# A change to a kernel

A Trainium2 kernel in raw Bass. Each change is traced through the code before it is run; then its result is given, and at the end why.

## The inputs

The reference program's inputs, by name, type and shape:

~~~text
x: float32 [32, 512, 640]
ctx_2048: float32 [32, 77, 1024]
L0_xattn_to_q_w: float32 [640, 640]
L0_xattn_to_k_w: float32 [1024, 640]
L0_xattn_to_v_w: float32 [1024, 640]
L0_xattn_to_k_object_w: float32 [1024, 640]
L0_xattn_to_v_object_w: float32 [1024, 640]
L0_xattn_to_k_others_w: float32 [1024, 640]
L0_xattn_to_v_others_w: float32 [1024, 640]
L0_xattn_to_k_ip_w: float32 [1024, 640]
L0_xattn_to_v_ip_w: float32 [1024, 640]
L0_xattn_to_out_w: float32 [640, 640]
L0_xattn_to_out_b: float32 [640]
~~~

## The kernel

This version passes the check below. Parts that the changes do not touch are left out, as marked.

~~~python
import concourse.bass as bass
from concourse import mybir
from contextlib import ExitStack
F32, F32R = mybir.dt.float32, mybir.dt.float32r
ALU = mybir.AluOpType
ACT = mybir.ActivationFunctionType
AX = mybir.AxisListType
B, S, C = 32, 512, 640
N_TXT, CA = 77, 1024
HD = 32
P = 128
CC = C // P
KC = CA // P
QT = S // P
HG = P // HD
GK = HG * N_TXT
SCALE = HD ** -0.5
TOK = B * N_TXT
HALF = C // 2
DMA = 16
TB = 256
BLOCKS = -(-TOK // TB)
LAST = TOK - (BLOCKS - 1) * TB
HEAD = 2
PAIRS = (BLOCKS - 1 - HEAD) // 2
TAIL = range(HEAD + 2 * PAIRS, BLOCKS)
WSLOTS = 8
CSLOTS = 4
CTILES = TB // P
def orders(*steps):
    return [[(word[0], int(word[1:] or 0)) for word in step.split()] for step in steps]
TENSOR = orders("P0 P1 S0 S1 Q0 Q1 P2 P3 S2 Q2 S3 Q3 Q4 V O0",
                "S0 S1 P0 P1 O1 S2 S3 P2 P3 Q0 Q1 Q2 Q3 Q4 V O2",
                "S0 S1 P0 P1 O3 S2 S3 P2 P3 Q0 Q1 Q2 Q3 Q4 V O4",
                "S0 S1 P0 P1 O5 S2 S3 P2 P3 Q0 Q1 Q2 X0 Q3 Q4 V X1 O6",
                "S0 S1 X2 P0 P1 Q0 X3 Q1 S2 X4 S3 P2 P3 Q2 Q3 Q4 V O7")
TENSOR_FIRST = orders("S0 S1 Q0 Q1 Q2 S2 S3 Q3 Q4",
                      "S0 S1 P0 P1 Q0 Q1 S2 Q2 S3 P2 P3 Q3 Q4 V",
                      "S0 S1 P0 P1 Q0 Q1 S2 Q2 S3 P2 P3 Q3 Q4 V",
                      "S0 S1 P0 P1 Q0 Q1 S2 Q2 S3 P2 P3 X0 Q3 Q4 V X1",
                      "S0 S1 X2 P0 P1 Q0 X3 Q1 S2 X4 S3 P2 P3 Q2 Q3 Q4 V")
SCALAR = orders("S0 S1 S2 Q V S3",
                "S0 S1 S2 S3 Q V",
                "S0 S1 S2 S3 Q V",
                "S0 S1 S2 S3 X0 Q V X1",
                "S0 X2 S1 X3 X4 S2 S3 Q V")
VECTOR = orders("P0 M0 M1 P1 R0 P2 R1 P3 M2 M3 R2 Q V R3 O0",
                "M0 M1 P0 P1 R0 R1 O1 M2 M3 P2 P3 R2 R3 Q V O2",
                "M0 M1 P0 P1 R0 R1 O3 M2 M3 P2 P3 R2 R3 Q V O4",
                "M0 M1 P0 P1 R0 R1 O5 M2 M3 P2 P3 R2 R3 X0 Q V X1 O6",
                "M0 M1 P0 P1 X2 R0 R1 M2 X3 X4 M3 P2 P3 R2 R3 Q V O7")
FILL = [item for step in TENSOR for item in step if item[0] in "OX"]
HALVES = 2 * QT
assert sorted(FILL) == [("O", k) for k in range(HALVES)] + [("X", c) for c in range(CC)]
CREDIT = 16
def tokens_of(j):
    return LAST if isinstance(j, int) and j == BLOCKS - 1 else TB
# ... lines 58 to 65 left out
def cross_attention(nc, x, ctx, wq, wk, wv, wo, bias, out):
    k_scratch = nc.dram_tensor("k_scratch", (2, C, TOK), F32, kind="Internal").ap()
    v_scratch = nc.dram_tensor("v_scratch", (TOK, C), F32, kind="Internal").ap()
    with ExitStack() as stack:
        def sbuf(name, shape, dtype=F32):
            return stack.enter_context(nc.sbuf_tensor(name, shape, dtype))
# ... lines 72 to 77 left out
        x_loaded = [stack.enter_context(nc.semaphore(f"x_loaded{i}")) for i in range(2)]
# ... lines 79 to 81 left out
def project_context(nc, ctx, wq, wk, wv, wo, kept, k_scratch, v_scratch, x_v, x_loaded):
    with ExitStack() as stack:
        def sbuf(name, shape, dtype=F32):
            return stack.enter_context(nc.sbuf_tensor(name, shape, dtype))
        def sem(name):
            return stack.enter_context(nc.semaphore(name))
        ident = kept["ident"]
# ... lines 89 to 93 left out
        k_out = sbuf("k_out", [P, 2, 2, TB])
        v_out = sbuf("v_out", [P, 2, HALF])
        bank = [stack.enter_context(nc.psum_tensor(f"p1_bank{i}", [P, 512], F32)) for i in range(6)]
        t_bank, k_bank, v_bank = bank[0:2], bank[2:4], bank[4:6]
# ... lines 98 to 102 left out
        k_done, k_high, k_split = sem("k_done"), sem("k_high"), sem("k_split")
# ... lines 104 to 108 left out
        WK_CHUNKS, WKV_CHUNKS = KC, 2 * KC
        def splits_at(j, m):
            if not isinstance(j, int) or j >= HEAD:
                return range(0)
            n0, n1 = [(WK_CHUNKS, WKV_CHUNKS), (WKV_CHUNKS, len(chunks))][j]
            each = -(-(n1 - n0) // CC)
            return range(n0 + m * each, min(n0 + (m + 1) * each, n1))
        TU = KC // 2
        VU = CTILES * 2
        def tiles_of(tokens):
            return [(t0, min(P, tokens - t0)) for t0 in range(0, tokens, P)]
        def v_units(tokens):
            return [(t0, rows, hf) for t0, rows in tiles_of(tokens) for hf in range(2)]
        block = stack.enter_context(nc.Block())
        @block.sync
        def _(sp):
            def load_block(j, parity):
                for i, (t0, rows) in enumerate(tiles_of(tokens_of(j))):
                    slot = parity * CTILES + i
                    if not isinstance(j, int) or j >= 2:
                        sp.wait_ge(t_done, TU * (j - 1))
                    sp.dma_start(ctx_raw[0:rows, slot, :], ctx[bass.ds(j * TB + t0, rows), :])\
                      .then_inc(c_loaded[slot], DMA)
            load_block(0, 0)
            for n, (dram, _, k) in enumerate(chunks):
                if n >= WSLOTS:
                    sp.wait_ge(w_split, n - WSLOTS + 1)
                sp.dma_start(stage[:, n % WSLOTS, :], dram[k * P:(k + 1) * P, :]).then_inc(w_loaded[n % WSLOTS], DMA)
                if n == KC - 1:
                    load_block(1, 1)
                if n == 2 * KC + 1:
                    load_block(2, 0)
            load_block(3, 1)
            sp.wait_ge(w_split, len(chunks))
            for b in range(2):
                sp.dma_start(kept["x_raw"][:, b, :, :], x_v[b]).then_inc(x_loaded[b], DMA)
            with sp.Fori(0, PAIRS - 1) as i:
                for half in range(2):
                    load_block(2 * i + (4 + half), half)
            for j in TAIL:
                load_block(j, j % 2)
        @block.gpsimd
        def _(pool):
            nc.gpsimd.memset(ident[:, :], 0.0).then_inc(id_zero, 1)
            pool.wait_ge(id_zero, 1)
            nc.gpsimd.affine_select(out=ident[:, :], in_=ident[:, :], compare_op=ALU.not_equal, fill=1.0,
                                    base=0, pattern=[[-1, P]], channel_multiplier=1).then_inc(id_ready, 1)
            def store(j, parity):
                tokens = tokens_of(j)
                for m in range(CC):
                    slot = (parity * CC + m) % 2
                    pool.wait_ge(k_split, CC * j + m + 1)
                    pool.dma_start(k_scratch[:, m * P:(m + 1) * P, bass.ds(j * TB, tokens)].rearrange("s p t -> p s t"),
                                   k_out[:, slot, :, 0:tokens]).then_inc(k_stored[slot], DMA)
                for u, (t0, rows, hf) in enumerate(v_units(tokens)):
                    pool.wait_ge(v_copied, VU * j + u + 1)
                    pool.dma_start(v_scratch[bass.ds(j * TB + t0, rows), hf * HALF:(hf + 1) * HALF],
                                   v_out[0:rows, u % 2, :]).then_inc(v_stored[u % 2], DMA)
            blocks(pool, store)
            for i in range(2):
                pool.wait_ge(k_stored[i], DMA * (CC * BLOCKS // 2))
                pool.wait_ge(v_stored[i], DMA * (VU * BLOCKS // 2))
        @block.scalar
        def _(act):
            def split_weights(which):
                for n in which:
                    _, dst, k = chunks[n]
                    act.wait_ge(w_loaded[n % WSLOTS], DMA * (n // WSLOTS + 1))
                    nc.scalar.activation(dst[:, 0, k, :], stage[:, n % WSLOTS, :], ACT.Copy).then_inc(w_high, 1)
            def context_high(j, parity, u):
                tokens = tokens_of(j)
                if not isinstance(j, int) or j >= 2:
                    act.wait_ge(v_done, VU * (j - 1))
                act.wait_ge(t_done, TU * j + u + 1)
                nc.scalar.activation(ctx_t[parity][:, 0, 2 * u:2 * u + 2, 0:tokens],
                                     t_bank[u % 2][:, 0:2 * tokens].rearrange("p (k t) -> p k t", k=2),
                                     ACT.Copy).then_inc(t_high, 1)
            def keys_high(j, parity, m):
                slot, tokens = (parity * CC + m) % 2, tokens_of(j)
                act.wait_ge(k_done, CC * j + m + 1)
                if not (isinstance(j, int) and CC * j + m < 2):
                    act.wait_ge(k_stored[slot], DMA // 2 * (CC * j + m - slot))
                nc.scalar.activation(k_out[:, slot, 0, 0:tokens].bitcast(F32R), k_bank[slot][:, 0:tokens],
                                     ACT.Copy).then_inc(k_high, 1)
            def values(j):
                for u, (_, rows, _) in enumerate(v_units(tokens_of(j))):
                    act.wait_ge(v_done, VU * j + u + 1)
                    if not (isinstance(j, int) and j == 0 and u < 2):
                        act.wait_ge(v_stored[u % 2], DMA * (VU // 2 * j + u // 2))
                    nc.scalar.activation(v_out[0:rows, u % 2, :], v_bank[u % 2][0:rows, 0:HALF],
                                         ACT.Copy).then_inc(v_copied, 1)
            for u in range(TU):
                context_high(0, 0, u)
            split_weights(range(WK_CHUNKS))
            def body(j, parity):
                for m in range(CC):
                    keys_high(j, parity, m)
                    if m < TU and not (isinstance(j, int) and j == BLOCKS - 1):
                        context_high(j + 1, 1 - parity, m)
                    split_weights(splits_at(j, m))
                values(j)
            blocks(act, body)
        @block.vector
        def _(dve):
            def split_weights(which):
                for n in which:
                    _, dst, k = chunks[n]
                    dve.wait_ge(w_high, n + 1)
                    nc.vector.tensor_tensor(dst[:, 1, k, :], stage[:, n % WSLOTS, :], dst[:, 0, k, :].bitcast(F32),
                                            ALU.subtract).then_inc(w_split, 1)
            def context_low(j, parity, u):
                tokens = tokens_of(j)
                dve.wait_ge(t_high, TU * j + u + 1)
                nc.vector.tensor_tensor(ctx_t[parity][:, 1, 2 * u:2 * u + 2, 0:tokens],
                                        t_bank[u % 2][:, 0:2 * tokens].rearrange("p (k t) -> p k t", k=2),
                                        ctx_t[parity][:, 0, 2 * u:2 * u + 2, 0:tokens].bitcast(F32),
                                        ALU.subtract).then_inc(t_split, 1)
            def keys_low(j, parity, m):
                slot, tokens = (parity * CC + m) % 2, tokens_of(j)
                dve.wait_ge(k_high, CC * j + m + 1)
                nc.vector.tensor_tensor(k_out[:, slot, 1, 0:tokens], k_bank[slot][:, 0:tokens],
                                        k_out[:, slot, 0, 0:tokens], ALU.subtract).then_inc(k_split, 1)
            for u in range(TU):
                context_low(0, 0, u)
            split_weights(range(WK_CHUNKS))
            def body(j, parity):
                for m in range(CC):
                    keys_low(j, parity, m)
                    if m < TU and not (isinstance(j, int) and j == BLOCKS - 1):
                        context_low(j + 1, 1 - parity, m)
                    split_weights(splits_at(j, m))
            blocks(dve, body)
        @block.tensor
        def _(pe):
            def transposes(j, parity, u):
                tokens = tokens_of(j)
# ... lines 245 to 287 left out
            def body(j, parity):
                for m in range(CC):
                    keys(j, parity, m)
                    if m < TU and not (isinstance(j, int) and j == BLOCKS - 1):
                        transposes(j + 1, 1 - parity, m)
                values(j, parity)
            blocks(pe, body)
def attend(nc, x_v, bias, out, kept, k_scratch, v_scratch, x_loaded):
    with ExitStack() as stack:
        def sbuf(name, shape, dtype=F32):
            return stack.enter_context(nc.sbuf_tensor(name, shape, dtype))
        def sem(name):
            return stack.enter_context(nc.semaphore(name))
        ident, x_raw, wq_s, wo_s = kept["ident"], kept["x_raw"], kept["wq"], kept["wo"]
# ... lines 302 to 304 left out
        q_t = [sbuf(f"q_t{i}", [P, 2, S], F32R) for i in range(2)]
        k_diag = sbuf("k_diag", [P, 2, CC, GK], F32R)
        v_sb = sbuf("v_sb", [N_TXT, CC, P])
        probs = [sbuf(f"probs{i}", [P, QT, HG, N_TXT]) for i in range(2)]
        probs_t = sbuf("probs_t", [N_TXT, HG, S])
        negmax = sbuf("negmax", [P, 2, QT, HG])
        sums = sbuf("sums", [P, 2, QT, HG])
        rsum = sbuf("rsum", [P, 2, QT, HG])
        o_t = [sbuf(f"o_t{i}", [P, 2, CC, S], F32R) for i in range(2)]
        bank = [stack.enter_context(nc.psum_tensor(f"p2_bank{i}", [P, 512], F32)) for i in range(8)]
        s_bank, pt_bank, q_bank, pv_bank, fill_bank = bank[0:2], bank[2:4], bank[4], bank[5], bank[6:8]
        bias_loaded, diag_zero = sem("bias_loaded"), sem("diag_zero")
        k_loaded = [sem(f"k_loaded{i}") for i in range(CC)]
        v_loaded = [sem(f"v_loaded{i}") for i in range(CC)]
        s_done, max_ready, exp_done = sem("s_done"), sem("max_ready"), sem("exp_done")
        rsum_ready, probs_ready = sem("rsum_ready"), sem("probs_ready")
        pt_done, pt_copied, pv_done = sem("pt_done"), sem("pt_copied"), sem("pv_done")
        q_done, q_high, q_ready = sem("q_done"), sem("q_high"), sem("q_ready")
        ot_high, ot_ready = sem("ot_high"), sem("ot_ready")
        xt_done, xt_high, xt_ready = sem("xt_done"), sem("xt_high"), sem("xt_ready")
        out_done, out_added = sem("out_done"), sem("out_added")
        x_bias_ready = sem("x_bias_ready")
        out_stored = [sem(f"out_stored{i}") for i in range(2)]
        out_v = out.rearrange("b (t p) c -> b t p c", p=P)
        TILES = CC * QT
        def batches(eng, body):
            body(0, 0, True, False)
            with eng.Fori(0, (B - 2) // 2) as i:
                for half in range(2):
                    body(2 * i + (1 + half), (1 + half) % 2, False, False)
            body(B - 1, (B - 1) % 2, False, True)
        def steps(order, b, parity, first, last):
            for g in range(CC):
                for kind, k in order[g]:
                    left_out = (kind == "O" and first or kind == "X" and last
                                or kind in "PV" and first and g == 0
                                or kind == "Q" and last and g == CC - 1)
                    if not left_out:
                        yield g, (parity + g) % 2, kind, k
        def before(b, g):
            return (b, g - 1) if g > 0 else (b - 1, CC - 1)
        def after(b, g):
            return (b, g + 1) if g < CC - 1 else (b + 1, 0)
        start_banks = [*fill_bank, *pt_bank, pv_bank]
        def fill_bank_of(kind, k, parity):
            return fill_bank[(parity + FILL.index((kind, k))) % 2]
        block = stack.enter_context(nc.Block())
        @block.sync
        def _(sp):
            def load_x(b, parity):
                sp.dma_start(x_raw[:, parity, :, :], x_v[b]).then_inc(x_loaded[parity], DMA)
            def load_k(b, g):
                for h in range(HG):
                    r = g * P + h * HD
                    sp.dma_start(k_diag[h * HD:(h + 1) * HD, :, g, h * N_TXT:(h + 1) * N_TXT].bitcast(F32),
                                 k_scratch[:, r:r + HD, bass.ds(b * N_TXT, N_TXT)].rearrange("s p t -> p s t"))\
                      .then_inc(k_loaded[g], DMA)
            def load_v(b, g):
                sp.dma_start(v_sb[:, g, :], v_scratch[bass.ds(b * N_TXT, N_TXT), g * P:(g + 1) * P])\
                  .then_inc(v_loaded[g], DMA)
            def store_out(b, parity, t):
                sp.wait_ge(out_added, HALVES * b + 2 * t + 2 + CREDIT)
                sp.dma_start(out_v[b][t], x_bias[:, parity, t, :]).then_inc(out_stored[parity], DMA)
            sp.dma_start(bias_all[:, :], bias.rearrange("(a n) -> a n", a=1).broadcast_to([P, C]))\
              .then_inc(bias_loaded, DMA)
            for g in range(CC):
                sp.wait_ge(diag_zero, g + 1)
                load_k(0, g)
                load_v(0, g)
            def body(b, parity, first, last):
                n = CC * b
                for g in range(CC):
                    for kind, k in TENSOR[g]:
                        if kind == "O" and k % 2 == 1 and not first:
                            store_out(b - 1, 1 - parity, k // 2)
                    if not last:
                        if not (first and g == 0):
                            sp.wait_ge(pv_done, n + g)
                            if g == 0:
                                load_v(b, CC - 1)
                            else:
                                load_v(b + 1, g - 1)
                        sp.wait_ge(s_done, TILES * b + QT * (g + 1))
                        load_k(b + 1, g)
                    elif g == 0:
                        sp.wait_ge(pv_done, n)
                        load_v(b, CC - 1)
                    if g == 2 and not (isinstance(b, int) and b + 2 >= B):
                        sp.wait_ge(x_bias_ready, QT * (b + 1))
                        load_x(b + 2, parity)
            body(0, 0, True, False)
            with sp.Fori(0, (B - 4) // 2) as i:
                for half in range(2):
                    body(2 * i + (1 + half), (1 + half) % 2, False, False)
            for b in (B - 3, B - 2, B - 1):
                body(b, b % 2, False, b == B - 1)
            for t in range(QT):
                store_out(B - 1, (B - 1) % 2, t)
            for i in range(2):
                sp.wait_ge(out_stored[i], DMA * QT * B // 2 + CREDIT)
        @block.gpsimd
        def _(pool):
            for g in range(CC):
                nc.gpsimd.memset(k_diag[:, :, g, :].bitcast(F32), 0.0).then_inc(diag_zero, 1)
            pool.sem_inc(out_stored[0], CREDIT)
            pool.sem_inc(out_stored[1], CREDIT)
            pool.wait_ge(bias_loaded, DMA)
            def add_bias(b, parity, t):
                pool.wait_ge(x_loaded[parity], DMA // 2 * (b - parity) + DMA)
                pool.wait_ge(out_stored[parity], DMA * QT // 2 * (b - parity) + CREDIT)
                nc.gpsimd.tensor_tensor(x_bias[:, parity, t, :], x_raw[:, parity, t, :], bias_all[:, :],
                                        ALU.add).then_inc(x_bias_ready, 1)
            def normalise(b, g, slot, t):
                pool.wait_ge(rsum_ready, TILES * b + QT * g + t + 1)
                nc.gpsimd.tensor_tensor(probs[slot][:, t, :, :], probs[slot][:, t, :, :],
                                        rsum[:, slot, t, :].unsqueeze(2).to_broadcast([P, HG, N_TXT]),
                                        ALU.mult).then_inc(probs_ready, 1)
            def body(b, parity, first, last):
                for g in range(CC):
                    slot = (parity + g) % 2
                    for t in range(QT):
                        normalise(b, g, slot, t)
                        if g == 1:
                            add_bias(b, parity, t)
            batches(pool, body)
        @block.scalar
        def _(act):
            def exps(b, g, slot, t):
                act.wait_ge(max_ready, TILES * b + QT * g + t + 1)
                if not (isinstance(b, int) and CC * b + g < 2):
                    act.wait_ge(pt_done, HG * (CC * b + g - 1))
                for h in range(HG):
                    last = nc.scalar.activation(probs[slot][:, t, h, :], s_bank[t % 2][:, h * N_TXT:(h + 1) * N_TXT],
                                                ACT.Exp, bias=negmax[:, slot, t, h:h + 1],
                                                accum_out=sums[:, slot, t, h:h + 1])
                last.then_inc(exp_done, 1)
            def q_high_part(n, slot):
                act.wait_ge(q_done, n + 1)
                nc.scalar.activation(q_t[slot][:, 0, :], q_bank[:, :], ACT.Copy, scale=SCALE).then_inc(q_high, 1)
            def ot_high_part(b, g, parity):
                act.wait_ge(pv_done, CC * b + g + 1)
                nc.scalar.activation(o_t[parity][:, 0, g, :], pv_bank[:, :], ACT.Copy).then_inc(ot_high, 1)
            def xt_high_part(b, c, from_bank):
                act.wait_ge(xt_done, CC * b + c + 1)
                nc.scalar.activation(x_t[:, 0, c, :], from_bank[:, :], ACT.Copy).then_inc(xt_high, 1)
            for c in range(CC):
                xt_high_part(0, c, start_banks[c])
            q_high_part(0, 0)
            def body(b, parity, first, last):
                for g, slot, kind, k in steps(SCALAR, b, parity, first, last):
                    if kind == "S":
                        exps(b, g, slot, k)
                    elif kind == "Q":
                        q_high_part(CC * b + g + 1, 1 - slot)
                    elif kind == "V":
                        ot_high_part(*before(b, g), parity if g > 0 else 1 - parity)
                    elif kind == "X":
                        xt_high_part(b + 1, k, fill_bank_of(kind, k, parity))
            batches(act, body)
            ot_high_part(B - 1, CC - 1, (B - 1) % 2)
        @block.vector
        def _(dve):
            def maxima(b, g, slot, t):
                dve.wait_ge(s_done, TILES * b + QT * g + t + 1)
                nc.vector.tensor_reduce(negmax[:, slot, t, :],
                                        s_bank[t % 2][:, 0:GK].rearrange("p (h k) -> p h k", k=N_TXT),
                                        AX.X, ALU.max, negate=True).then_inc(max_ready, 1)
            def reciprocals(b, g, slot, t):
                dve.wait_ge(exp_done, TILES * b + QT * g + t + 1)
                nc.vector.reciprocal(rsum[:, slot, t, :], sums[:, slot, t, :]).then_inc(rsum_ready, 1)
            def copy_probs_t(n, h):
                dve.wait_ge(pt_done, HG * n + h + 1)
                if not (isinstance(n, int) and n == 0):
                    dve.wait_ge(pv_done, n)
                nc.vector.tensor_copy(probs_t[:, h, :], pt_bank[h % 2][0:N_TXT, :]).then_inc(pt_copied, 1)
            def q_low_part(n, slot):
                dve.wait_ge(q_high, n + 1)
                nc.vector.scalar_tensor_tensor(out=q_t[slot][:, 1, :], in0=q_bank[:, :], scalar=SCALE,
                                               in1=q_t[slot][:, 0, :].bitcast(F32), op0=ALU.mult,
                                               op1=ALU.subtract).then_inc(q_ready, 1)
            def ot_low_part(b, g, parity):
                dve.wait_ge(ot_high, CC * b + g + 1)
                nc.vector.tensor_tensor(o_t[parity][:, 1, g, :], pv_bank[:, :], o_t[parity][:, 0, g, :].bitcast(F32),
                                        ALU.subtract).then_inc(ot_ready, 1)
            def xt_low_part(b, c, from_bank):
                dve.wait_ge(xt_high, CC * b + c + 1)
                nc.vector.tensor_tensor(x_t[:, 1, c, :], from_bank[:, :], x_t[:, 0, c, :].bitcast(F32),
                                        ALU.subtract).then_inc(xt_ready, 1)
            def add_output(b, k, parity, from_bank):
                t, hf = k // 2, k % 2
                dve.wait_ge(out_done, HALVES * b + k + 1)
                dve.wait_ge(x_bias_ready, QT * b + t + 1)
                tile = x_bias[:, parity, t, hf * HALF:(hf + 1) * HALF]
                nc.vector.tensor_tensor(tile, from_bank[:, 0:HALF], tile, ALU.add).then_inc(out_added, 1)
            dve.sem_inc(out_added, CREDIT)
            for c in range(CC):
                xt_low_part(0, c, start_banks[c])
            q_low_part(0, 0)
            def body(b, parity, first, last):
                for g, slot, kind, k in steps(VECTOR, b, parity, first, last):
                    if kind == "M":
                        maxima(b, g, slot, k)
                    elif kind == "R":
                        reciprocals(b, g, slot, k)
                    elif kind == "P":
                        copy_probs_t(CC * b + g - 1, k)
                    elif kind == "Q":
                        q_low_part(CC * b + g + 1, 1 - slot)
                    elif kind == "V":
                        ot_low_part(*before(b, g), parity if g > 0 else 1 - parity)
                    elif kind == "X":
                        xt_low_part(b + 1, k, fill_bank_of(kind, k, parity))
                    elif kind == "O":
                        add_output(b - 1, k, 1 - parity, fill_bank_of(kind, k, parity))
            batches(dve, body)
            for h in range(HG):
                copy_probs_t(CC * B - 1, h)
            ot_low_part(B - 1, CC - 1, (B - 1) % 2)
            for k in range(HALVES):
                add_output(B - 1, k, (B - 1) % 2, fill_bank[k % 2])
        @block.tensor
        def _(pe):
            PASSES = ((0, 0), (1, 0), (0, 1))
            def transpose_x(b, c, parity, to_bank):
                if c == 0:
                    pe.wait_ge(x_loaded[parity], DMA // 2 * (b - parity) + DMA)
                for t in range(QT):
                    last = nc.tensor.transpose(to_bank[:, t * P:(t + 1) * P],
                                               x_raw[:, parity, t, c * P:(c + 1) * P], ident[:, :])
                last.then_inc(xt_done, 1)
            def project_q(b, g, c):
                if g == 0:
                    pe.wait_ge(xt_ready, CC * b + c + 1)
                if c == 0 and not (isinstance(b, int) and CC * b + g == 0):
                    pe.wait_ge(q_ready, CC * b + g)
                for i, (w, a) in enumerate(PASSES):
                    last = nc.tensor.matmul(q_bank[:, :], wq_s[:, w, c, g * P:(g + 1) * P], x_t[:, a, c, :],
                                            start=c == 0 and i == 0, stop=c == CC - 1 and i == 2)
                if c == CC - 1:
                    last.then_inc(q_done, 1)
            def scores(b, g, slot, t):
                if t == 0:
                    pe.wait_ge(q_ready, CC * b + g + 1)
                    pe.wait_ge(k_loaded[g], HG * DMA * (b + 1))
                if not (isinstance(b, int) and QT * g + t < 2):
                    pe.wait_ge(exp_done, TILES * b + QT * g + t - 1)
                for i, (q, k) in enumerate(PASSES):
                    last = nc.tensor.matmul(s_bank[t % 2][:, 0:GK], q_t[slot][:, q, t * P:(t + 1) * P],
                                            k_diag[:, k, g, :], start=i == 0, stop=i == 2)
                last.then_inc(s_done, 1)
            def transpose_probs(n, slot, h):
                if h == 0:
                    pe.wait_ge(probs_ready, QT * (n + 1))
                if not (isinstance(n, int) and n == 0 and h < 2):
                    pe.wait_ge(pt_copied, HG * n + h - 1)
                for t in range(QT):
                    last = nc.tensor.transpose(pt_bank[h % 2][0:N_TXT, t * P:(t + 1) * P], probs[slot][:, t, h, :],
                                               ident[:, :])
                last.then_inc(pt_done, 1)
            def sum_values(b, g):
                n = CC * b + g
                pe.wait_ge(v_loaded[g], DMA * (b + 1))
                if not (isinstance(b, int) and n == 0):
                    pe.wait_ge(ot_ready, n)
                pe.wait_ge(pt_copied, HG * (n + 1))
                for h in range(HG):
                    last = nc.tensor.matmul(pv_bank[h * HD:(h + 1) * HD, :], v_sb[:, g, h * HD:(h + 1) * HD],
                                            probs_t[:, h, :], start=True, stop=True)
                last.then_inc(pv_done, 1)
            def project_out(b, k, parity, to_bank):
                t, hf = k // 2, k % 2
                for c in range(CC):
                    if k == 0 and c in (0, CC - 1):
                        pe.wait_ge(ot_ready, CC * b + (CC - 1 if c == 0 else CC))
                    for i, (o, w) in enumerate(PASSES):
                        last = nc.tensor.matmul(to_bank[:, 0:HALF], o_t[parity][:, o, c, t * P:(t + 1) * P],
                                                wo_s[:, w, c, hf * HALF:(hf + 1) * HALF],
                                                start=c == 0 and i == 0, stop=c == CC - 1 and i == 2)
                last.then_inc(out_done, 1)
            def wait_fill_bank(kind, k, b, first, last):
                at = FILL.index((kind, k))
                user, number = FILL[at - 2]
                of = b - 1 if at < 2 else b
                if user == "O" and not first:
                    pe.wait_ge(out_added, HALVES * (of - 1) + number + 1 + CREDIT)
                elif user == "X" and not last:
                    pe.wait_ge(xt_ready, CC * (of + 1) + number + 1)
            for c in range(CC):
                transpose_x(0, c, 0, start_banks[c])
            for c in range(CC):
                project_q(0, 0, c)
            def body(b, parity, first, last):
                for g, slot, kind, k in steps(TENSOR_FIRST if first else TENSOR, b, parity, first, last):
                    if kind == "S":
                        scores(b, g, slot, k)
                    elif kind == "P":
                        transpose_probs(CC * b + g - 1, 1 - slot, k)
                    elif kind == "Q":
                        project_q(*after(b, g), k)
                    elif kind == "V":
                        sum_values(*before(b, g))
                    elif kind == "X":
                        wait_fill_bank(kind, k, b, first, last)
                        transpose_x(b + 1, k, 1 - parity, fill_bank_of(kind, k, parity))
                    elif kind == "O":
                        wait_fill_bank(kind, k, b, first, last)
                        project_out(b - 1, k, 1 - parity, fill_bank_of(kind, k, parity))
            batches(pe, body)
            last_slot = (CC * B - 1) % 2
            for h in range(HG):
                transpose_probs(CC * B - 1, last_slot, h)
            sum_values(B - 1, CC - 1)
            for k in range(HALVES):
                if k >= 2:
                    pe.wait_ge(out_added, HALVES * (B - 1) + k - 1 + CREDIT)
                else:
                    pe.wait_ge(out_added, HALVES * (B - 1) + CREDIT)
                project_out(B - 1, k, (B - 1) % 2, fill_bank[k % 2])
_INS = ["x", "ctx_2048", "L0_xattn_to_q_w", "L0_xattn_to_k_w", "L0_xattn_to_v_w", "L0_xattn_to_out_w",
        "L0_xattn_to_out_b"]
def kernel(**inputs):
# ... lines 626 to 631 left out
    x, ctx, wq, wk, wv, wo, bias = (
        nc.dram_tensor(f"in_{n}", arrays[f"in_{n}"].shape, F32, kind="ExternalInput").ap() for n in _INS)
    out = nc.dram_tensor("out", (B, S, C), F32, kind="ExternalOutput").ap()
# ... lines 635 to 638 left out
~~~

## The check

Each version is built for the chip and then run in the instruction-level simulator with its race detector on. The run must end, and the outputs must be finite and agree with the reference within bounds. A version can fail by a data race, a semaphore race, a deadlock, NaN or inf, wrong values, a read of memory that it has not written, or a refusal by the build. The simulator fills memory that was never written with NaN and refuses most reads of bytes that still belong to an earlier tile. The race detector takes semaphore waits and drains, with what follows from them, as order. Queue order serves between TensorE's matmuls and transposes, except in the row-tile case below; on another engine it does not order a compute instruction's write after an earlier compute instruction's read, whatever the distance. It also counts as data races, when nothing orders them, two engines on one PSUM bank and 32-partition quadrant, reads included; two matmuls from different row tiles of one tiling mode into one bank and quadrant; and two Pool instructions in which different Q7 cores both read or both write the same 16 partitions, the cores being counted from each operand's start partition. A wait on an engine's compute instruction covers its earlier compute instructions. Most reads of SBUF or PSUM bytes last written under another tensor's name are refused, padding included.

## Change 1, to the kernel above

~~~diff
--- before.py
+++ after.py
@@ -14,6 +14,10 @@
 QT = S // P
 HG = P // HD
 GK = HG * N_TXT
+SQ = 32
+KB = -(-N_TXT // SQ)
+ROW = (HG - 1) * N_TXT + KB * SQ + 1
+MOVES = KB * (P // SQ)
 SCALE = HD ** -0.5
 TOK = B * N_TXT
 HALF = C // 2
@@ -29,26 +33,21 @@
 CTILES = TB // P
 def orders(*steps):
     return [[(word[0], int(word[1:] or 0)) for word in step.split()] for step in steps]
-TENSOR = orders("P0 P1 S0 S1 Q0 Q1 P2 P3 S2 Q2 S3 Q3 Q4 V O0",
-                "S0 S1 P0 P1 O1 S2 S3 P2 P3 Q0 Q1 Q2 Q3 Q4 V O2",
-                "S0 S1 P0 P1 O3 S2 S3 P2 P3 Q0 Q1 Q2 Q3 Q4 V O4",
-                "S0 S1 P0 P1 O5 S2 S3 P2 P3 Q0 Q1 Q2 X0 Q3 Q4 V X1 O6",
-                "S0 S1 X2 P0 P1 Q0 X3 Q1 S2 X4 S3 P2 P3 Q2 Q3 Q4 V O7")
-TENSOR_FIRST = orders("S0 S1 Q0 Q1 Q2 S2 S3 Q3 Q4",
-                      "S0 S1 P0 P1 Q0 Q1 S2 Q2 S3 P2 P3 Q3 Q4 V",
-                      "S0 S1 P0 P1 Q0 Q1 S2 Q2 S3 P2 P3 Q3 Q4 V",
-                      "S0 S1 P0 P1 Q0 Q1 S2 Q2 S3 P2 P3 X0 Q3 Q4 V X1",
-                      "S0 S1 X2 P0 P1 Q0 X3 Q1 S2 X4 S3 P2 P3 Q2 Q3 Q4 V")
-SCALAR = orders("S0 S1 S2 Q V S3",
+TENSOR = orders("S0 S1 S2 S3 Q0 Q1 Q2 Q3 Q4 V O0",
+                "S0 S1 S2 S3 Q0 Q1 Q2 Q3 Q4 O1 V O2",
+                "S0 S1 S2 S3 Q0 Q1 Q2 Q3 Q4 O3 V O4",
+                "S0 S1 S2 S3 Q0 Q1 Q2 Q3 Q4 X0 X1 O5 X2 X3 V",
+                "S0 S1 S2 S3 X4 O6 Q0 Q1 Q2 Q3 Q4 V O7")
+SCALAR = orders("S0 S1 S2 S3 Q V",
                 "S0 S1 S2 S3 Q V",
                 "S0 S1 S2 S3 Q V",
-                "S0 S1 S2 S3 X0 Q V X1",
-                "S0 X2 S1 X3 X4 S2 S3 Q V")
-VECTOR = orders("P0 M0 M1 P1 R0 P2 R1 P3 M2 M3 R2 Q V R3 O0",
-                "M0 M1 P0 P1 R0 R1 O1 M2 M3 P2 P3 R2 R3 Q V O2",
-                "M0 M1 P0 P1 R0 R1 O3 M2 M3 P2 P3 R2 R3 Q V O4",
-                "M0 M1 P0 P1 R0 R1 O5 M2 M3 P2 P3 R2 R3 X0 Q V X1 O6",
-                "M0 M1 P0 P1 X2 R0 R1 M2 X3 X4 M3 P2 P3 R2 R3 Q V O7")
+                "S0 S1 S2 S3 Q X0 X1 X2 X3 V",
+                "S0 X4 S1 S2 S3 Q V")
+VECTOR = orders("M0 M1 M2 M3 R0 R1 T0 R2 T1 R3 T2 T3 Q V",
+                "M0 M1 M2 M3 O0 R0 R1 T0 R2 T1 R3 T2 T3 Q O1 V",
+                "M0 M1 M2 M3 O2 R0 R1 T0 R2 T1 R3 T2 T3 Q O3 V",
+                "M0 M1 M2 M3 O4 R0 R1 T0 R2 T1 R3 T2 T3 Q X0 X1 O5 X2 X3 V",
+                "M0 M1 M2 M3 X4 R0 R1 T0 R2 T1 R3 T2 T3 O6 Q V O7")
 FILL = [item for step in TENSOR for item in step if item[0] in "OX"]
 HALVES = 2 * QT
 assert sorted(FILL) == [("O", k) for k in range(HALVES)] + [("X", c) for c in range(CC)]
@@ -189,7 +188,7 @@
                 if not (isinstance(j, int) and CC * j + m < 2):
                     act.wait_ge(k_stored[slot], DMA // 2 * (CC * j + m - slot))
                 nc.scalar.activation(k_out[:, slot, 0, 0:tokens].bitcast(F32R), k_bank[slot][:, 0:tokens],
-                                     ACT.Copy).then_inc(k_high, 1)
+                                     ACT.Copy, scale=SCALE).then_inc(k_high, 1)
             def values(j):
                 for u, (_, rows, _) in enumerate(v_units(tokens_of(j))):
                     act.wait_ge(v_done, VU * j + u + 1)
@@ -226,8 +225,9 @@
             def keys_low(j, parity, m):
                 slot, tokens = (parity * CC + m) % 2, tokens_of(j)
                 dve.wait_ge(k_high, CC * j + m + 1)
-                nc.vector.tensor_tensor(k_out[:, slot, 1, 0:tokens], k_bank[slot][:, 0:tokens],
-                                        k_out[:, slot, 0, 0:tokens], ALU.subtract).then_inc(k_split, 1)
+                nc.vector.scalar_tensor_tensor(out=k_out[:, slot, 1, 0:tokens], in0=k_bank[slot][:, 0:tokens],
+                                               scalar=SCALE, in1=k_out[:, slot, 0, 0:tokens], op0=ALU.mult,
+                                               op1=ALU.subtract).then_inc(k_split, 1)
             for u in range(TU):
                 context_low(0, 0, u)
             split_weights(range(WK_CHUNKS))
@@ -305,20 +305,22 @@
         q_t = [sbuf(f"q_t{i}", [P, 2, S], F32R) for i in range(2)]
         k_diag = sbuf("k_diag", [P, 2, CC, GK], F32R)
         v_sb = sbuf("v_sb", [N_TXT, CC, P])
-        probs = [sbuf(f"probs{i}", [P, QT, HG, N_TXT]) for i in range(2)]
+        probs = sbuf("probs", [P, QT, ROW])
+        turned = [sbuf(f"turned{i}", [P, HG, KB, QT, SQ]) for i in range(2)]
         probs_t = sbuf("probs_t", [N_TXT, HG, S])
         negmax = sbuf("negmax", [P, 2, QT, HG])
         sums = sbuf("sums", [P, 2, QT, HG])
         rsum = sbuf("rsum", [P, 2, QT, HG])
         o_t = [sbuf(f"o_t{i}", [P, 2, CC, S], F32R) for i in range(2)]
         bank = [stack.enter_context(nc.psum_tensor(f"p2_bank{i}", [P, 512], F32)) for i in range(8)]
-        s_bank, pt_bank, q_bank, pv_bank, fill_bank = bank[0:2], bank[2:4], bank[4], bank[5], bank[6:8]
+        s_bank, q_bank, pv_bank, fill_bank = bank[0:4], bank[4], bank[5], bank[6:8]
         bias_loaded, diag_zero = sem("bias_loaded"), sem("diag_zero")
         k_loaded = [sem(f"k_loaded{i}") for i in range(CC)]
         v_loaded = [sem(f"v_loaded{i}") for i in range(CC)]
         s_done, max_ready, exp_done = sem("s_done"), sem("max_ready"), sem("exp_done")
         rsum_ready, probs_ready = sem("rsum_ready"), sem("probs_ready")
-        pt_done, pt_copied, pv_done = sem("pt_done"), sem("pt_copied"), sem("pv_done")
+        probs_zero, probs_turned, pv_done = sem("probs_zero"), sem("probs_turned"), sem("pv_done")
+        probs_moved = [sem(f"probs_moved{i}") for i in range(2)]
         q_done, q_high, q_ready = sem("q_done"), sem("q_high"), sem("q_ready")
         ot_high, ot_ready = sem("ot_high"), sem("ot_ready")
         xt_done, xt_high, xt_ready = sem("xt_done"), sem("xt_high"), sem("xt_ready")
@@ -326,6 +328,15 @@
         x_bias_ready = sem("x_bias_ready")
         out_stored = [sem(f"out_stored{i}") for i in range(2)]
         out_v = out.rearrange("b (t p) c -> b t p c", p=P)
+        def heads_of(t):
+            return probs[:, t, 0:GK].rearrange("p (h k) -> p h k", k=N_TXT)
+        def tiles_of(columns):
+            return columns.rearrange("p (t i q) -> p t i q", t=QT, q=SQ)
+        def rows_of(columns):
+            return columns.rearrange("p (i t q) -> p t i q", t=QT, q=SQ)
+        def squares_of(t):
+            whole = probs[:, t, :]
+            return bass.AP(whole.tensor, whole.offset, [whole.ap[0], [N_TXT, HG], [SQ, KB], [1, SQ]])
         TILES = CC * QT
         def batches(eng, body):
             body(0, 0, True, False)
@@ -337,7 +348,7 @@
             for g in range(CC):
                 for kind, k in order[g]:
                     left_out = (kind == "O" and first or kind == "X" and last
-                                or kind in "PV" and first and g == 0
+                                or kind == "V" and first and g == 0
                                 or kind == "Q" and last and g == CC - 1)
                     if not left_out:
                         yield g, (parity + g) % 2, kind, k
@@ -345,7 +356,7 @@
             return (b, g - 1) if g > 0 else (b - 1, CC - 1)
         def after(b, g):
             return (b, g + 1) if g < CC - 1 else (b + 1, 0)
-        start_banks = [*fill_bank, *pt_bank, pv_bank]
+        start_banks = [*fill_bank, *s_bank[2:4], pv_bank]
         def fill_bank_of(kind, k, parity):
             return fill_bank[(parity + FILL.index((kind, k))) % 2]
         block = stack.enter_context(nc.Block())
@@ -365,6 +376,17 @@
             def store_out(b, parity, t):
                 sp.wait_ge(out_added, HALVES * b + 2 * t + 2 + CREDIT)
                 sp.dma_start(out_v[b][t], x_bias[:, parity, t, :]).then_inc(out_stored[parity], DMA)
+            def move_probs(b, g, slot):
+                n = CC * b + g
+                sp.wait_ge(probs_turned, QT * (n + 1))
+                if not (isinstance(n, int) and n == 0):
+                    sp.wait_ge(pv_done, n)
+                for i in range(P // SQ):
+                    for kb in range(KB):
+                        rows = min(SQ, N_TXT - kb * SQ)
+                        sp.dma_start(probs_t[kb * SQ:kb * SQ + rows, :, i * P:(i + 1) * P],
+                                     turned[slot][i * SQ:i * SQ + rows, :, kb, :, :].rearrange("p h t q -> p h (t q)"))\
+                          .then_inc(probs_moved[slot], DMA)
             sp.dma_start(bias_all[:, :], bias.rearrange("(a n) -> a n", a=1).broadcast_to([P, C]))\
               .then_inc(bias_loaded, DMA)
             for g in range(CC):
@@ -374,24 +396,28 @@
             def body(b, parity, first, last):
                 n = CC * b
                 for g in range(CC):
-                    for kind, k in TENSOR[g]:
-                        if kind == "O" and k % 2 == 1 and not first:
-                            store_out(b - 1, 1 - parity, k // 2)
+                    if not first:
+                        for kind, k in TENSOR[g - 1] if g > 0 else ():
+                            if kind == "O" and k % 2 == 1:
+                                store_out(b - 1, 1 - parity, k // 2)
                     if not last:
-                        if not (first and g == 0):
-                            sp.wait_ge(pv_done, n + g)
-                            if g == 0:
-                                load_v(b, CC - 1)
+                        if not (first and g < 2):
+                            sp.wait_ge(pv_done, n + g - 1)
+                            if g < 2:
+                                load_v(b, g + CC - 2)
                             else:
-                                load_v(b + 1, g - 1)
+                                load_v(b + 1, g - 2)
                         sp.wait_ge(s_done, TILES * b + QT * (g + 1))
                         load_k(b + 1, g)
-                    elif g == 0:
-                        sp.wait_ge(pv_done, n)
-                        load_v(b, CC - 1)
-                    if g == 2 and not (isinstance(b, int) and b + 2 >= B):
+                    elif g < 2:
+                        sp.wait_ge(pv_done, n + g - 1)
+                        load_v(b, g + CC - 2)
+                    if g == 3 and not (isinstance(b, int) and b + 2 >= B):
                         sp.wait_ge(x_bias_ready, QT * (b + 1))
                         load_x(b + 2, parity)
+                    move_probs(b, g, (parity + g) % 2)
+                if not first:
+                    store_out(b - 1, 1 - parity, QT - 1)
             body(0, 0, True, False)
             with sp.Fori(0, (B - 4) // 2) as i:
                 for half in range(2):
@@ -406,6 +432,7 @@
         def _(pool):
             for g in range(CC):
                 nc.gpsimd.memset(k_diag[:, :, g, :].bitcast(F32), 0.0).then_inc(diag_zero, 1)
+            nc.gpsimd.memset(probs[:, :, GK:ROW], 0.0).then_inc(probs_zero, 1)
             pool.sem_inc(out_stored[0], CREDIT)
             pool.sem_inc(out_stored[1], CREDIT)
             pool.wait_ge(bias_loaded, DMA)
@@ -416,7 +443,7 @@
                                         ALU.add).then_inc(x_bias_ready, 1)
             def normalise(b, g, slot, t):
                 pool.wait_ge(rsum_ready, TILES * b + QT * g + t + 1)
-                nc.gpsimd.tensor_tensor(probs[slot][:, t, :, :], probs[slot][:, t, :, :],
+                nc.gpsimd.tensor_tensor(heads_of(t), heads_of(t),
                                         rsum[:, slot, t, :].unsqueeze(2).to_broadcast([P, HG, N_TXT]),
                                         ALU.mult).then_inc(probs_ready, 1)
             def body(b, parity, first, last):
@@ -431,16 +458,16 @@
         def _(act):
             def exps(b, g, slot, t):
                 act.wait_ge(max_ready, TILES * b + QT * g + t + 1)
-                if not (isinstance(b, int) and CC * b + g < 2):
-                    act.wait_ge(pt_done, HG * (CC * b + g - 1))
+                if not (isinstance(b, int) and CC * b + g == 0):
+                    act.wait_ge(probs_turned, TILES * b + QT * (g - 1) + t + 1)
                 for h in range(HG):
-                    last = nc.scalar.activation(probs[slot][:, t, h, :], s_bank[t % 2][:, h * N_TXT:(h + 1) * N_TXT],
+                    last = nc.scalar.activation(heads_of(t)[:, h, :], s_bank[t][:, h * N_TXT:(h + 1) * N_TXT],
                                                 ACT.Exp, bias=negmax[:, slot, t, h:h + 1],
                                                 accum_out=sums[:, slot, t, h:h + 1])
                 last.then_inc(exp_done, 1)
             def q_high_part(n, slot):
                 act.wait_ge(q_done, n + 1)
-                nc.scalar.activation(q_t[slot][:, 0, :], q_bank[:, :], ACT.Copy, scale=SCALE).then_inc(q_high, 1)
+                nc.scalar.activation(tiles_of(q_t[slot][:, 0, :]), rows_of(q_bank[:, :]), ACT.Copy).then_inc(q_high, 1)
             def ot_high_part(b, g, parity):
                 act.wait_ge(pv_done, CC * b + g + 1)
                 nc.scalar.activation(o_t[parity][:, 0, g, :], pv_bank[:, :], ACT.Copy).then_inc(ot_high, 1)
@@ -467,21 +494,24 @@
             def maxima(b, g, slot, t):
                 dve.wait_ge(s_done, TILES * b + QT * g + t + 1)
                 nc.vector.tensor_reduce(negmax[:, slot, t, :],
-                                        s_bank[t % 2][:, 0:GK].rearrange("p (h k) -> p h k", k=N_TXT),
+                                        s_bank[t][:, 0:GK].rearrange("p (h k) -> p h k", k=N_TXT),
                                         AX.X, ALU.max, negate=True).then_inc(max_ready, 1)
             def reciprocals(b, g, slot, t):
                 dve.wait_ge(exp_done, TILES * b + QT * g + t + 1)
                 nc.vector.reciprocal(rsum[:, slot, t, :], sums[:, slot, t, :]).then_inc(rsum_ready, 1)
-            def copy_probs_t(n, h):
-                dve.wait_ge(pt_done, HG * n + h + 1)
-                if not (isinstance(n, int) and n == 0):
-                    dve.wait_ge(pv_done, n)
-                nc.vector.tensor_copy(probs_t[:, h, :], pt_bank[h % 2][0:N_TXT, :]).then_inc(pt_copied, 1)
+            def turn_probs(b, g, slot, t):
+                n = CC * b + g
+                if isinstance(n, int) and n == 0 and t == 0:
+                    dve.wait_ge(probs_zero, 1)
+                dve.wait_ge(probs_ready, TILES * b + QT * g + t + 1)
+                if t == 0 and not (isinstance(n, int) and n < 2):
+                    dve.wait_ge(probs_moved[slot], DMA * MOVES // 2 * (n - slot))
+                nc.vector.transpose(turned[slot][:, :, :, t, :].rearrange("p h k q -> p (h k) q"),
+                                    squares_of(t)).then_inc(probs_turned, 1)
             def q_low_part(n, slot):
                 dve.wait_ge(q_high, n + 1)
-                nc.vector.scalar_tensor_tensor(out=q_t[slot][:, 1, :], in0=q_bank[:, :], scalar=SCALE,
-                                               in1=q_t[slot][:, 0, :].bitcast(F32), op0=ALU.mult,
-                                               op1=ALU.subtract).then_inc(q_ready, 1)
+                nc.vector.tensor_tensor(tiles_of(q_t[slot][:, 1, :]), rows_of(q_bank[:, :]),
+                                        tiles_of(q_t[slot][:, 0, :].bitcast(F32)), ALU.subtract).then_inc(q_ready, 1)
             def ot_low_part(b, g, parity):
                 dve.wait_ge(ot_high, CC * b + g + 1)
                 nc.vector.tensor_tensor(o_t[parity][:, 1, g, :], pv_bank[:, :], o_t[parity][:, 0, g, :].bitcast(F32),
@@ -506,8 +536,8 @@
                         maxima(b, g, slot, k)
                     elif kind == "R":
                         reciprocals(b, g, slot, k)
-                    elif kind == "P":
-                        copy_probs_t(CC * b + g - 1, k)
+                    elif kind == "T":
+                        turn_probs(b, g, slot, k)
                     elif kind == "Q":
                         q_low_part(CC * b + g + 1, 1 - slot)
                     elif kind == "V":
@@ -517,8 +547,6 @@
                     elif kind == "O":
                         add_output(b - 1, k, 1 - parity, fill_bank_of(kind, k, parity))
             batches(dve, body)
-            for h in range(HG):
-                copy_probs_t(CC * B - 1, h)
             ot_low_part(B - 1, CC - 1, (B - 1) % 2)
             for k in range(HALVES):
                 add_output(B - 1, k, (B - 1) % 2, fill_bank[k % 2])
@@ -546,27 +574,18 @@
                 if t == 0:
                     pe.wait_ge(q_ready, CC * b + g + 1)
                     pe.wait_ge(k_loaded[g], HG * DMA * (b + 1))
-                if not (isinstance(b, int) and QT * g + t < 2):
-                    pe.wait_ge(exp_done, TILES * b + QT * g + t - 1)
+                if not (isinstance(b, int) and CC * b + g == 0):
+                    pe.wait_ge(exp_done, TILES * b + QT * (g - 1) + t + 1)
                 for i, (q, k) in enumerate(PASSES):
-                    last = nc.tensor.matmul(s_bank[t % 2][:, 0:GK], q_t[slot][:, q, t * P:(t + 1) * P],
+                    last = nc.tensor.matmul(s_bank[t][:, 0:GK], q_t[slot][:, q, t * P:(t + 1) * P],
                                             k_diag[:, k, g, :], start=i == 0, stop=i == 2)
                 last.then_inc(s_done, 1)
-            def transpose_probs(n, slot, h):
-                if h == 0:
-                    pe.wait_ge(probs_ready, QT * (n + 1))
-                if not (isinstance(n, int) and n == 0 and h < 2):
-                    pe.wait_ge(pt_copied, HG * n + h - 1)
-                for t in range(QT):
-                    last = nc.tensor.transpose(pt_bank[h % 2][0:N_TXT, t * P:(t + 1) * P], probs[slot][:, t, h, :],
-                                               ident[:, :])
-                last.then_inc(pt_done, 1)
-            def sum_values(b, g):
+            def sum_values(b, g, slot):
                 n = CC * b + g
                 pe.wait_ge(v_loaded[g], DMA * (b + 1))
                 if not (isinstance(b, int) and n == 0):
                     pe.wait_ge(ot_ready, n)
-                pe.wait_ge(pt_copied, HG * (n + 1))
+                pe.wait_ge(probs_moved[slot], DMA * MOVES // 2 * (n - slot) + DMA * MOVES)
                 for h in range(HG):
                     last = nc.tensor.matmul(pv_bank[h * HD:(h + 1) * HD, :], v_sb[:, g, h * HD:(h + 1) * HD],
                                             probs_t[:, h, :], start=True, stop=True)
@@ -594,15 +613,13 @@
             for c in range(CC):
                 project_q(0, 0, c)
             def body(b, parity, first, last):
-                for g, slot, kind, k in steps(TENSOR_FIRST if first else TENSOR, b, parity, first, last):
+                for g, slot, kind, k in steps(TENSOR, b, parity, first, last):
                     if kind == "S":
                         scores(b, g, slot, k)
-                    elif kind == "P":
-                        transpose_probs(CC * b + g - 1, 1 - slot, k)
                     elif kind == "Q":
                         project_q(*after(b, g), k)
                     elif kind == "V":
-                        sum_values(*before(b, g))
+                        sum_values(*before(b, g), 1 - slot)
                     elif kind == "X":
                         wait_fill_bank(kind, k, b, first, last)
                         transpose_x(b + 1, k, 1 - parity, fill_bank_of(kind, k, parity))
@@ -611,9 +628,7 @@
                         project_out(b - 1, k, 1 - parity, fill_bank_of(kind, k, parity))
             batches(pe, body)
             last_slot = (CC * B - 1) % 2
-            for h in range(HG):
-                transpose_probs(CC * B - 1, last_slot, h)
-            sum_values(B - 1, CC - 1)
+            sum_values(B - 1, CC - 1, last_slot)
             for k in range(HALVES):
                 if k >= 2:
                     pe.wait_ge(out_added, HALVES * (B - 1) + k - 1 + CREDIT)
~~~

### Trace

1. The hunks in order.
- Constants: SQ=32, KB=3, ROW=3·77+96+1=328, MOVES=12.
- Order tables: P leaves, T enters, TENSOR_FIRST leaves, FILL changes.
- keys_high and keys_low apply SCALE to k_out.
- Buffers: `probs` becomes one [P,4,328] tensor; `turned` x2 is [P,4,3,4,32]; s_bank takes four banks; pt_bank goes; semaphores probs_zero, probs_turned, probs_moved[2] appear.
- Views: heads_of, tiles_of, rows_of, squares_of; start_banks uses s_bank[2:4].
- sync: move_probs, later store_out and load_v, load_x at g==3.
- Pool: memset of the pad, normalise in place.
- Scalar: exps wait on probs_turned; q_high permutes.
- Vector: turn_probs, q_low permutes.
- Tensor: scores, sum_values, the loop tail.

2. Transpose input. `squares_of` gives [whole.ap[0], [77,4],[32,3],[1,32]]: the last column is 231+64+31=326, inside 328. For h<3, columns 77h+77..77h+95 are the next head's data; for h=3, columns 308..326 are pad. Who writes pad 308..327? `memset(probs[:, :, GK:ROW], 0.0)`, incremented into probs_zero, and `dve.wait_ge(probs_zero, 1)` stands before the first turn. Head columns: exps write 0..307. All bytes are written.

3. Transpose output. `turned[slot][:, :, :, t, :]` rearranged "p h k q -> p (h k) q": h stride 384, k stride 128, so (h k) merges at stride 128 with 12 entries. Input order is (h, kb, q), 12 squares. The Trainium skill on the vector engine says its transpose works in independent 32x32 blocks, so turned[32i+r, h, kb, t, q] = probs[32i+q, t, 77h+32kb+r]. Input is 4-D with the partition, output 3-D, counts both 384. An in/out shape mismatch might be asked about; the total count agrees and the code flattens only the output, which had four dimensions like the input. Both operands are fp32 in SBUF.

4. Move. For i and kb, rows=32,32,13. Source `turned[slot][32i:32i+rows, :, kb, :, :]` as p h (t q): 4x128 elements; destination probs_t[32kb.., :, 128i..128i+128]. So probs_t[32kb+r, h, 128i+32t+q] holds the probability of tile t, row 32i+q. Does the column order match tokens? rows_of on q_bank: "p (i t q) -> p t i q" puts token 128i+32t+q at tile t, row 32i+q in q_t. Score tile t, partition 32i+q is token 128i+32t+q. Column 128i+32t+q of probs_t is thus that token, natural order. Head h's diagonal block of k_diag is unaffected. The values are consistent.

5. SCALE. k = SCALE·k_bank, with high in F32R and low = k_bank·SCALE − high. q is now unscaled, high copied and low subtracted. Scores keep one factor. keys_low reads k_bank from PSUM and k_out from SBUF, one PSUM input. keys_high's write view is F32R as before. q_low has one PSUM input and tiles_of(high) in matching shape.

6. probs is shared between steps. exps(n,t) waits probs_turned ≥ 4(n−1)+t+1, meaning turn of (n−1,t) ended, the last reader of that slice; normalise preceded it. Normalise reads rsum_ready 4n+t+1, after exp_done, so exps are covered. In VECTOR, turns of step n−1 precede M0 of n. exps(n,0) also needs max_ready. Is scalar order against s_bank right? scores(n,t) waits exp_done 4(n−1)+t+1, so exps(n−1,t) ended; maxima ended before it through max_ready. At n=0 the initial users of s_bank[2:4] are x transposes c=2,3, read by scalar and vector; scores(0,0) waits q_ready 1, given by q_low_part after xt_low_part on the vector engine, so they are covered.

7. sums and rsum. sums[slot] with two slots: exps(n) rewrites sums of n−2; reciprocal(n−2) preceded probs_turned of n−1. rsum[slot] at n rewritten by reciprocals after vector's own turn of n−2, which waited probs_ready, so normalise ended. negmax: maxima(n) overwrites what exps(n−2) read; vector waited exp_done in R3 of n−2. All ordered by waits.

8. turned and probs_t. turn(n) t==0, n≥2: probs_moved[slot] ≥ 192/2·(n−slot)=96(n−slot). For n=2, slot 0: 192, which is the full moves of step 0. n=3, slot 1: 96·2=192. Slot is (parity+g)%2, and CC is odd, so it equals n%2. Moves into probs_t wait pv_done n, so sum_values(n−1) ended reading. sum_values waits 96(n−slot)+192. Could one semaphore be met by different increments? Slot s moves of n+2 need probs_turned(n+2), whose first turn waited for all of n's moves. Each wait asks for the full total. The move waits probs_turned 4(n+1), the total then being final.

9. Deadlock across the sync queue. In step g: store_out(b−1) for odd O in TENSOR[g−1], then waits pv_done n+g−1, s_done of this step, load_k, then move_probs waiting probs_turned of this step and pv_done n. pv_done n means sum_values(n−1), issued on tensor as V in step n after S and Q. Q of step n needs q_ready n+1, given earlier, and at g=4 xt_ready for X4. V needs probs_moved of n−1, issued in the previous sync step. Vector Q then V follows T; T needs normalise and, from n=2 on, probs_moved of step n−2. Scores need k_loaded[g] from batch b−1. No cycle. Tensor g=1: O1 before V; out needs ot_ready of (b−1) 5, produced by V at g=0. Vector O1 comes after Q and before V, matching.

10. Tensor O0 at g=0 follows V: project_out waits ot_ready 5b, produced by vector V at g=0, preceded by nothing blocked. Vector O0 sits in g=1 after M3; scores of g=1 precede nothing on O0. O1 uses the other bank. Fill waits: O2 needs out_added of O0, done in g=1. g=3: X0 waits O4 out, which vector has before R0; X0's predecessor two back is O3,O4 in FILL order O0..O4,X0,X1,O5,X2,X3,X4,O6,O7. X0 waits O3; X1 waits O4; O5 waits X0's xt_ready; X2 waits X1; X3 waits O5; X4 waits X2; O6 waits X3; O7 waits X4. Vector order is X0 X1 O5 X2 X3 V / X4 / O6. Tensor V in g=3 follows X3, and scalar gives X3 before V. Next batch: O0 waits O6, O1 waits O7. Vector does O7 at the end of g=4. Tensor O7 follows V; vector V precedes O7. FILL length is 13, odd, so bank parity flips per batch, matching `parity + index`.

11. Is FILL bank agreement kept in the tail? B−1 is odd, parity 1: O7 index 12, bank (1+12)%2=1; O6 bank 0. Tail k=0 uses bank 0 and waits out_added 8(B−1)+16. In the first batch, X0 skips O waits; X0 (index 5) in fill_bank[1], c=1's start bank; q_ready covers it.

12. x_raw and x_bias. transpose_x(b+1) now runs in g=3 and g=4. load_x(b+2, parity) at g==3 of b overwrites x_raw[parity], read by transposes of b in batch b−1 and by add_bias at g=1; wait x_bias_ready 4(b+1) covers Pool. The tensor reads ended before q_ready of step 5b, behind s_done waited on sync. add_bias waits x_loaded 8(b−parity)+16 and out_stored for x_bias; store_out(b−1,3) is issued at the end of body b, and add_bias(b+1) waits it at its g=1.

13. Would add_bias delay then deadlock? Pool at g=1 of b+1 waits out stored of b−1, stored at the end of sync body b: it needs O7 of b−1, vector at end of b. No cycle; vector T(b+1, g=1) waits later only. The Pool interleaves normalise, add_bias(t): normalise(t=1) follows. load_x for b+2 was waited at x_loaded, issued in body b. Fine.

14. load_v(b+1,g−2) after pv_done n+g−1 means step n+g−2 ended, the reader of v_sb[g−2]. For g<2: load_v(b, g+3), pv_done n+g−1 covers step (b−1,g+3). Tensor needs v(b,3) in batch b. Later. load_k rewrites after s_done. Tail at last: both of g<2 load columns 3 and 4 of B−1. Final counts of v_loaded agree.

15. Pool hazards. The memset and normalise touch different columns. Normalise reads and writes the same partitions with the same cores; start partition is 0 throughout. k_diag memsets likewise. Two DVE inputs start at partition 0. The transposes' move DMAs start at 32i in dim 0, with element steps after, legal. A DMA `p h t q -> p h (t q)` merges contiguous t,q at 128. move destinations are disjoint.

16. PSUM. s_bank[t] is written by tensor, then read by vector (M), then scalar waits max_ready. scores(n+1,t) is in its own bank. q_bank: project_q(n+1) waits q_ready. pv_bank row tiles: rhs has 77 partitions, four column groups, unchanged. Does V at pv_bank wait ot_ready n? Yes. Start use of pv_bank (c=4) is covered by q_ready.

17. Space. probs: previously 2·4·308·4=9,856 bytes; now 4·328·4=5,248 plus turned 2·1,536·4=12,288, a growth of 7,680 bytes per partition. The other allocations are partly left out, so no total can be formed. Removed: `ident` is still used by transpose_x.

18. The riskiest new access is the turn of probs into `turned`, closed by `probs_moved[slot]`, `probs_ready` and `probs_zero`. The squares read beyond a head hold written bytes, and 13-row moves discard them. sum_values in B−1 uses last_slot 159%2=1, matching. No failing line was found; the remaining doubt is the hand-built pattern and the unseen space total. Forecast: it passes.

Verdict before the run: it passes the check (chance of passing: 77 in 100).

### Result

The version failed with a data race.

~~~text
PsumBankConflict: PSUM bank conflict (core 0): PE WRITE(p2_bank6) and the earlier DVE READ(p2_bank6) both use PSUM bank 6, partitions 0-31, and nothing orders them: the earlier instruction is DVE instruction #2731 and engine PE is only synchronized with DVE instructions through #2730.
Prior Instruction I-5583 : DVE TensorTensor wait:S[x_bias_ready]>=122 out=[dt.float32@x_bias_set+960:[[5120, 128], [1, 320]]] in=[dt.float32@p2_bank6_set:[[512, 128], [1, 320]], dt.float32@x_bias_set+960:[[5120, 128], [1, 320]]] op=AluOpType.add  update:S[out_added]++1
Current Instruction I-7132 :  PE Matmult out=[dt.float32@p2_bank6_set:[[512, 128], [1, 320]]] in=[dt.float32r@wo_split_set+320:[[6400, 128], [1, 320]], dt.float32r@o_t0_set+256:[[5120, 128], [1, 128]]] start_tensor_calc=True stop_tensor_calc=False tile_size=(128, 128) tile_position=(0, 0) 
~~~

## Trying a fix

The DVE read waits `x_bias_ready` >= 122 and starts at `x_bias` +960: `add_output` of batch 30, k=3. The PE write takes `o_t0` +256 and `wo` +320: `project_out` of batch 30, k=5. Both run in the last body, in `fill_bank[0]`. The new TENSOR puts X0 and X1 before O5, so `wait_fill_bank` looks up X0 for O5. With `last` the X items are left out, and it waits for nothing. The real predecessor is O3, which VECTOR now puts after Q, so no `q_ready` wait covers it. O6 likewise looks up X3 and lacks a wait for O5; O7 looks up X4, behind which stands O4. The lookup must step back, two items at a time, to the bank's last actual user. Mending it there covers all three.

~~~diff
--- before.py
+++ after.py
@@ -602,7 +602,9 @@
                 last.then_inc(out_done, 1)
             def wait_fill_bank(kind, k, b, first, last):
-                at = FILL.index((kind, k))
-                user, number = FILL[at - 2]
-                of = b - 1 if at < 2 else b
+                at, back = FILL.index((kind, k)), 2
+                while last and FILL[at - back][0] == "X":
+                    back += 2
+                user, number = FILL[at - back]
+                of = b - 1 if at < back else b
                 if user == "O" and not first:
                     pe.wait_ge(out_added, HALVES * (of - 1) + number + 1 + CREDIT)
~~~

In the last body O5 now waits for O3's `out_added`, O6 for O5's and O7 for O4's. Each addition stands earlier in VECTOR and needs only tensor work already issued, so no cycle appears. Other bodies keep their waits; in the first, X3 skips O5, but X2's wait for X1 covers X0. No space is added. The remaining risk is a fault in the final steps or in the values that this report hid. Chance of passing: 86 in 100.

The patched version passed the check.

The pass confirms that the waits close the reported race and expose no second fault; the patched version was not run on a chip. The patch cures the fault and keeps the whole change. O6's wait fills a gap that no message named, and no run tested it alone. O7's wait is redundant, since V's `ot_ready` wait already covers O4.

## Why change 1 failed

The deciding rule is the check's own: two engines on one PSUM bank and quadrant need order, reads included. In the old tables the same lookup had gaps at O6 and O7, but each came after V, whose `pt_copied` wait covered the earlier adds. The Trainium skill's PSUM page says that such an overlap raises an error and corrupts data, so a chip run can give wrong outputs; whether the accesses overlap in time there was not tested.

The trace in hindsight. Step 10 went wrong. It wrote "O5 waits X0's xt_ready", which holds for the middle batches, and assumed that the item two places back always exists. For `last`, `steps` drops X, and `elif user == "X" and not last` gives no wait. Listing the tensor queue's waits before O5 (`q_ready`, `exp_done`, O4's wait on O2) would have shown that none reaches past Q to O3.

The same walk takes O6, at index 11, past X3 to O5, and no wait before it reaches past the Q in VECTOR's "Q X0 X1 O5", so by the code it was unordered too; the patched version orders it. Step 11 checked bank parity for the tail and O7, but not the last body's waits.

Step 10's "X0 waits O4 out" is also false, though harmless: two places back from index 5 is O3, as the same step says later. Step 18's pass rested on this incomplete check.

To carry over. When a change reorders items that share alternating PSUM banks, walk each item's predecessor wait in the first and last bodies with the left-out items removed. Check too which waits used to stand before each item, since moving it ahead of them can expose a skipped wait.
